# A change to a kernel

A Trainium2 kernel in raw Bass. Each change is traced through the code before it is run; then its result is given, and at the end why.

## The inputs

From the reference program:

~~~python
kernel_name = 'mk_perceiver_d2_seqx_r2_b63b6f'
~~~

The reference program's inputs, by name, type and shape:

~~~text
x: float32 [2, 128, 512]
ctx_1024: float32 [2, 2048, 512]
L0_xattn_Wq: float32 [512, 1024]
L0_xattn_bq: float32 [1024]
L0_xattn_Wk: float32 [512, 1024]
L0_xattn_bk: float32 [1024]
L0_xattn_Wv: float32 [512, 1024]
L0_xattn_bv: float32 [1024]
L0_xattn_Wo: float32 [1024, 512]
L0_xattn_bo: float32 [512]
L0_xattn_ln_gamma: float32 [512]
L0_xattn_ln_beta: float32 [512]
L0_attn_Wq: float32 [512, 512]
L0_attn_Wk: float32 [512, 512]
L0_attn_Wv: float32 [512, 512]
L0_attn_Wo: float32 [512, 512]
L0_attn_Wg: float32 [512, 512]
L0_attn_Wgk: float32 [512, 16]
L0_attn_Wb: float32 [512, 16]
L0_attn_bb: float32 [16]
L0_attn_A_log: float32 [16]
L0_attn_conv_q_w: float32 [512, 4]
L0_attn_conv_k_w: float32 [512, 4]
L0_attn_conv_v_w: float32 [512, 4]
L0_attn_gnorm_w: float32 [32]
L0_attn_dt_bias: float32 [16]
L0_ffn_gate_w: float32 [8, 512]
L0_ffn_w1: float32 [8, 2048, 512]
L0_ffn_w2: float32 [8, 512, 2048]
L0_ffn_w3: float32 [8, 2048, 512]
L1_xattn_Wq: float32 [512, 512]
L1_xattn_Wkv: float32 [64, 512]
L1_xattn_Wc: float32 [512, 512]
L1_attn_Wq: float32 [512, 512]
L1_attn_bq: float32 [512]
L1_attn_Wk: float32 [512, 512]
L1_attn_bk: float32 [512]
L1_attn_Wv: float32 [512, 512]
L1_attn_bv: float32 [512]
L1_attn_Wo: float32 [512, 512]
L1_attn_bo: float32 [512]
L1_ffn_w1_w: float32 [2048, 512]
L1_ffn_w1_s: float32 [2048]
L1_ffn_w2_w: float32 [2048, 512]
L1_ffn_w2_s: float32 [2048]
L1_ffn_h1_w: float32 [2048, 2048]
L1_ffn_h1_s: float32 [2048]
L1_ffn_h2_w: float32 [2048, 2048]
L1_ffn_h2_s: float32 [2048]
L1_ffn_w3_w: float32 [512, 2048]
L1_ffn_w3_s: float32 [512]
~~~

## The kernel

This version passes the check below. Parts that the changes do not touch are left out, as marked.

~~~python
from contextlib import ExitStack
import numpy as np
import concourse.bass as bass
from concourse import mybir
P = 128
B = 2
D = 512
C = D // P
T = B * P
CTX = 2048
KB = CTX // 512
KC = CTX // P
H = 16
PAIRS = H // 2
DK = D // H
TAPS = 4
E = 8
# ... lines 18 to 21 left out
RING = 4
LEVELS = 7
# ... lines 24 to 35 left out
CONST_NAMES = ["ident", "le", "gt", "low0", "low1", "low2", "low3", "low4", "low5", "low6", "up0",
               "ropec", "ropes", "partner", "group", "iota"]
CONST = {n: P * i for i, n in enumerate(CONST_NAMES)}
NCONST = P * len(CONST_NAMES)
# ... lines 40 to 43 left out
COLS = {"x0_bq": (0, PAIRS), "x0_bk": (8, PAIRS), "x0_bv": (16, PAIRS), "convw": (24, 3 * C * TAPS),
# ... lines 45 to 73 left out
def build(nc, x, ctxT, ctx_rows, wq, wk, wv, stream, small, cols, rows, consts, out):
# ... lines 75 to 78 left out
    ds = bass.ds
    with ExitStack() as ctx:
        def sb(name, shape, dt=fp32):
            return ctx.enter_context(nc.sbuf_tensor(name, shape, dt))
        def sem(name):
            return ctx.enter_context(nc.semaphore(name))
        x_res = sb("x_res", [P, B, D])
        xn = sb("xn", [P, B, D])
        xnT = sb("xnT", [P, C, T])
        cst = sb("cst", [P, NCONST])
# ... lines 89 to 99 left out
        epst = sb("epst", [P, 2])
        psum = ctx.enter_context(nc.psum_tensor("psum", [P, 8, 512], fp32))
        def C_(name, w=P):
            return cst[:, CONST[name]:CONST[name] + w]
# ... lines 104 to 106 left out
        def K_(name, i=0, n=1):
            return col[:, COLS[name][0] + i:COLS[name][0] + i + n]
        def S_(name):
            a, w = SMALL[name]
            return sml[:, a:a + C * w].rearrange("p (c n) -> p c n", c=C)
        def view(at, *shape, one_pass=False):
            n = int(np.prod(shape))
            assert at + n <= ARENA, (at, shape)
            if one_pass:
                assert at // ARENA_R == (at + n - 1) // ARENA_R, (at, shape)
                v = arena_r[at // ARENA_R][:, at % ARENA_R:at % ARENA_R + n]
            else:
                v = arena[:, at:at + n]
            if len(shape) == 1:
                return v
            letters = "abcd"[:len(shape)]
            return v.rearrange(f"p ({' '.join(letters)}) -> p {' '.join(letters)}",
                               **dict(zip(letters[:-1], shape[:-1])))
        def block(k):
            return ring[k % RING][:, :].rearrange("p (c n) -> p c n", c=C)
        def per_row(ap, n):
            return ap.unsqueeze(1).to_broadcast([P, n, ap.shape[-1]])
        def per_elem(ap, n):
            return ap.unsqueeze(2).to_broadcast([P, ap.shape[-1], n])
# ... lines 131 to 154 left out
        def need(pe, k, more_rounds=None):
            turn = 16 * (k // RING + 1)
            pe.wait_ge(blk_arrived[k % RING], turn if more_rounds is None else more_rounds * 16 + turn)
        def link(dve, ins, count=[0]):
            count[0] += 1
            ins.then_inc(v_chain, 1)
            dve.wait_ge(v_chain, count[0])
# ... lines 162 to 196 left out
                    last = nc.tensor.transpose(psum[:, b, c * P:(c + 1) * P], xn[:, b, c * P:(c + 1) * P], C_("ident"))
# ... lines 198 to 304 left out
        def unit_pe(pe, bn, j, m, second, pauses):
            n = j + 1
            pe.wait_ge(kq_evac, j * 5 + 5)
            for h in range(2):
# ... lines 309 to 314 left out
                if pauses is NOTHING:
                    if h == 0:
                        pe.wait_ge(head_done, 2 * H - 2)
# ... lines 318 to 327 left out
                        last = nc.tensor.transpose(psum[:, kb, q * P:(q + 1) * P], pbuf[:, kc * P:(kc + 1) * P], C_("ident"))
# ... lines 329 to 342 left out
        def cross0_pe(pe):
# ... lines 344 to 356 left out
            pe.wait_ge(head_done, 2 * H)
# ... lines 358 to 368 left out
        def evac_k_dve(dve, n, hp, kb, place, own_bank):
            dve.wait_ge(kq_filled, n * 5 + (kb + 1))
            nc.vector.tensor_scalar(kT[place][:, kb * 512:(kb + 1) * 512], psum[:, 4 if own_bank else 4 + kb % 2, :],
                                    col[:, ds(hp + COLS["x0_bk"][0], 1)], None, ALU.add).then_inc(kq_evac, 1)
# ... lines 373 to 385 left out
        def unit_dve(dve, b, j, hp, m, second, pauses, hpn, switch=False):
# ... lines 387 to 420 left out
            for h in range(2):
                nc.vector.tensor_scalar(attnT[64 * h:64 * h + 64, ds(hp, 1), b * P:(b + 1) * P],
                                        psum[64 * h:64 * h + 64, 6 + h, 0:P].unsqueeze(1),
                                        col[64 * h:64 * h + 64, ds(hp + COLS["x0_bv"][0], 1)], None, ALU.add).then_inc(head_done, 1)
# ... lines 425 to 436 left out
        def out_std_act(act, b):
            act.wait_ge(x0_var, b + 1)
            nc.scalar.activation(std[:, b:b + 1], mv[:, b, 1:2], ACT.Sqrt, bias=epst[:, 0:1]).then_inc(x0_std, 1)
# ... lines 440 to 465 left out
        def split_wk_act(act, n):
            act.wait_ge(wk_arrived, n * 16 + 16)
            nc.scalar.copy(wk_sb[0], wk_in).then_inc(wk_hi, 1)
        def split_wv_act(act, m):
            act.wait_ge(wv_arrived, m * 16 + 16)
            nc.scalar.copy(wv_sb[0], wv_in).then_inc(wv_hi, 1)
        def split_ctx_act(act, b, kb):
            act.wait_ge(ctx_arrived[kb], b * 16 + 16)
            k = slice(kb * 512, (kb + 1) * 512)
            nc.scalar.copy(cx[0][:, :, k], cx_in[:, :, k]).then_inc(ctx_hi, 1)
        def evac_v_act(act, items, m):
            for item in items:
                if item[0] == "v":
                    i = int(item[1])
                    act.wait_ge(v_filled, m * 8 + (i + 1))
                    nc.scalar.copy(vv[i // 4][:, i % 4 * 2:i % 4 * 2 + 2, :],
                                   psum[:, 7 - i % 2 * 2, :].rearrange("p (q n) -> p q n", q=2)).then_inc(v_evac, 1)
        def unit_act(act, j, m, second, pauses, switch=False):
# ... lines 484 to 490 left out
            for h in range(2):
                u = j * 2 + h
                act.wait_ge(nmax_ready, u * 2 + 2)
                nc.scalar.activation(pbuf, psum[:, 0:KB, :].rearrange("p a n -> p (a n)"), ACT.Exp, bias=nmax[:, 1:2],
                                     scale=0.125, accum_out=rsum[:, 0:1]).then_inc(exp_ready, 1)
# ... lines 496 to 499 left out
                for kb in range(2, 4):
                    act.wait_ge(pT_filled, u * 4 + (kb + 1))
                    nc.scalar.copy(pT[h][:, 4 * kb:4 * kb + 4, :], psum[:, kb, :].rearrange("p (q t) -> p q t", q=4)).then_inc(pT_a, 1)
# ... lines 503 to 520 left out
        BH = B * H
        G8 = BH // 4
        dec = view(0, BH, P)
        etm = dec
        gm = view(4096, BH, P)
        um = gm
        m1 = gm
        pm = view(8192, BH, P)
        at = view(12288, BH, P)
        xi = view(16384, BH, P)
        xt = view(20480, BH, P)
        xpad = view(24576, 3 * C, B, P + TAPS - 1)
        yc = view(24576 + 3 * C * B * (P + TAPS - 1), 3 * C, B, P)
# ... lines 534 to 540 stand in the diff
        qzm = view(20480, B, C, 4, P)
        wmix = view(24576, B, D)
        osb = view(24576 + B * D, B, D)
        osq = view(24576 + 2 * B * D, B, D)
        oT = view(24576 + 3 * B * D, C, T)
        gs = xn
        z = sb("z", [P, B, 2 * H])
        za = sb("za", [P, B, H])
        zl = sb("zl", [P, B, H])
        gdec = sb("gdec", [P, B, H])
        beta = sb("beta", [P, B, H])
        alog = sb("alog", [P, H])
        oss = sb("oss", [P, BH])
        orn = sb("orn", [P, BH])
        mix_proj = sem("mix_proj")
# ... lines 556 to 562 stand in the diff
        conv = sem("conv")
        pad_clear = sem("pad_clear")
        mix_silu = sem("mix_silu")
        sq_ready = sem("sq_ready")
        ss_filled = sem("ss_filled")
        ss_root = sem("ss_root")
        qkn_ready = sem("qkn_ready")
        turn_filled = sem("turn_filled")
        vtok_filled = sem("vtok_filled")
        vtok_ready = sem("vtok_ready")
        gm_ready = sem("gm_ready")
        dec_filled = sem("dec_filled")
        dec_exp = sem("dec_exp")
        masked_ready = sem("masked_ready")
        kk_filled = sem("kk_filled")
# ... lines 578 to 584 stand in the diff
        xx_filled = sem("xx_filled")
        w_filled = sem("w_filled")
        w_ready = sem("w_ready")
        o_filled = sem("o_filled")
        oss_ready = sem("oss_ready")
        oss_root = sem("oss_root")
        on_ready = sem("on_ready")
        oT_filled = sem("oT_filled")
        oT_ready = sem("oT_ready")
        def four(ap, g):
# ... lines 595 to 600 stand in the diff
                need(pe, BLK_MIX + m)
                for cc in range(C):
                    n = C * m + cc
                    for c in range(C):
                        last = nc.tensor.matmul(psum[:, 2 + n // 2, (n % 2) * T:(n % 2) * T + T],
# ... lines 606 to 661 stand in the diff
                        last = nc.tensor.matmul(psum[:, g % 2, i * P:(i + 1) * P], etm[:, 4 * g + i, :],
                                                xi[:, 4 * g + i, :], start=True, stop=True)
# ... lines 664 to 689 stand in the diff
                    last = nc.tensor.matmul(psum[:, 2 + b, h * DK:(h + 1) * DK], pm[:, b * H + h, :],
                                            wmix[:, b, h * DK:(h + 1) * DK], start=True, stop=True)
                last.then_inc(o_filled, 1)
            pe.wait_ge(on_ready, 1)
            for b in range(B):
                for c in range(C):
                    last = nc.tensor.transpose(psum[:, 4 + b, c * P:(c + 1) * P], osb[:, b, c * P:(c + 1) * P], C_("ident"))
                last.then_inc(oT_filled, 1)
# ... lines 698 to 704 left out
        def mixer_act(act):
            norm_act(act, 1)
            act.wait_ge(pad_clear, 1)
            for i in range(3 * C // 2):
                m = i // 2
                if i % 2:
                    act.wait_ge(blk_used, BLK_MIX + m + 1)
                else:
# ... lines 713 to 742 stand in the diff
            act.wait_ge(oss_ready, 1)
            nc.scalar.activation(orn[:, :], oss[:, :], ACT.Sqrt, bias=epst[:, 0:1], scale=1.0 / DK).then_inc(oss_root, 1)
            for b in range(B):
                act.wait_ge(oT_filled, b + 1)
                nc.scalar.copy(oT[:, :, b * P:(b + 1) * P], psum[:, 4 + b, :].rearrange("p (c t) -> p c t", c=C)).then_inc(oT_ready, 1)
# ... lines 748 to 763 stand in the diff
                                    per_row(dtbb, B), ALU.add).then_inc(mix_z, 1)
            dve.wait_ge(mix_z, 1)
            nc.vector.scalar_tensor_tensor(za[:, :, :], z[:, :, 0:H], -1.0, z[:, :, 0:H], ALU.mult, ALU.max).then_inc(mix_z, 1)
# ... lines 767 to 775 stand in the diff
            dve.wait_ge(qkn_ready, 1)
            qk16 = qk.rearrange("p n b t -> p (n b) t")
            y16 = yc_flat[:, 0:2 * C * T].rearrange("p (a n) -> p a n", a=2 * C * B)
            link(dve, nc.vector.tensor_tensor(qk16, y16, per_row(C_("ropec"), 2 * C * B), ALU.mult))
# ... lines 780 to 817 stand in the diff
            link(dve, nc.vector.tensor_copy(osb, psum[:, 2:4, :]))
            link(dve, nc.vector.tensor_tensor(osq, osb, osb, ALU.mult))
            nc.vector.reduce_sum(oss[:, :], q32, AX.X).then_inc(oss_ready, 1)
            dve.wait_ge(oss_root, 1)
            link(dve, nc.vector.reciprocal(orn[:, :], orn[:, :]))
            link(dve, nc.vector.tensor_tensor(o32, o32, per_elem(orn[:, :], DK), ALU.mult))
            link(dve, nc.vector.tensor_tensor(o32, o32, per_row(R_("mix_gnorm"), BH), ALU.mult))
            nc.vector.tensor_tensor(osb, osb, gs[:, :, :], ALU.mult).then_inc(on_ready, 1)
            dve.wait_ge(blk_used, BLK_MIX + 5)
            link(dve, nc.vector.tensor_tensor(x_res[:, :, :], x_res[:, :, :], psum[:, 6:8, :], ALU.add))
# ... lines 828 to 831 left out
        gt = {n: sb("gt_" + n, [P, B, E]) for n in ("abs", "rank", "top1", "top2", "rest", "weight")}
# ... lines 833 to 870 left out
        def experts_pe(pe):
            norm_pe(pe, 2)
            for b in range(B):
                for c in range(C):
                    last = nc.tensor.matmul(psum[:, 6, b * E:(b + 1) * E], xnT[:, c, b * P:(b + 1) * P],
                                            S_("gate")[:, c, :], start=c == 0, stop=c == C - 1)
            last.then_inc(gate_filled, 1)
            pe.wait_ge(chosen_ready, 1)
            chosen = gt["rest"]
            nc.tensor.matmul(psum[:, 7, 0:E], C_("le"), chosen[:, 0, :], start=True, stop=True)
            nc.tensor.matmul(psum[:, 7, E:2 * E], C_("le"), chosen[:, 1, :], start=True, stop=False)
            for o in (E, 2 * E):
                for i, w in enumerate(("le", "gt")):
                    last = nc.tensor.matmul(psum[:, 7, o:o + E], C_(w), chosen[:, 0, :],
                                            start=o == 2 * E and i == 0, stop=o == E and i == 1)
            for i, w in enumerate(("le", "gt")):
# ... lines 887 to 940 left out
                    last = nc.tensor.transpose(psum[:, e // 2, o:o + P], selw[:, b, e, :], C_("ident"))
# ... lines 942 to 964 left out
                    last = nc.tensor.transpose(psum[:, b, c * P:(c + 1) * P], accT[:, c, b * P:(b + 1) * P], C_("ident"))
            last.then_inc(accT_filled, 1)
        def experts_act(act):
            norm_act(act, 2)
            act.wait_ge(gdist_ready, 1)
            nc.scalar.activation(gexp[:, :, :, :], gdist[:, :, :, :], ACT.Exp, scale=-1.0).then_inc(gexp_ready, 1)
            act.wait_ge(overfull_known, 1)
            most = act.value_load(overfull[0:1, 0:1], min_val=0, max_val=T)
            def silus(width, dst):
                with act.Fori(0, E) as e:
                    for u in range(FQ):
                        for f in range(4):
                            up_ready(act, e, u, 0, f)
                            nc.scalar.activation(dst[:, f, :], psum[:, f, 0:width], ACT.Silu).then_inc(silu_ready, 1)
            with act.If(most > P):
                silus(T, hsilu)
            with act.Else():
                for n in range(8):
                    act.wait_ge(xg_filled, n + 1)
                    nc.scalar.copy(xgT[:, n % 4, 4 * (n // 4):4 * (n // 4) + 4, :], bank4(n)).then_inc(xg_ready, 1)
                silus(P, ssilu)
        def gates_dve(dve):
# ... lines 987 to 1011 left out
            tt(g["rest"], g["top1"], g["top2"], ALU.add).then_inc(chosen_ready, 1)
# ... lines 1013 to 1018 left out
            tt(g["weight"], g["top1"], g["top2"], ALU.add).then_inc(acc_upd, 1)
# ... lines 1020 to 1035 left out
        def dense_experts_dve(dve):
            with dve.Fori(0, E) as e:
                dve.wait_ge(acc_upd, e * B + 1)
                nc.vector.tensor_copy(wcur[:, :].unsqueeze(2), gt["weight"][:, :, ds(e, 1)]).then_inc(wcur_ready, 1)
# ... lines 1040 to 1046 left out
                for b in range(B):
                    nc.vector.scalar_tensor_tensor(acc[:, b, :], psum[:, 4 + b, :], wcur[:, b:b + 1], acc[:, b, :],
                                                   ALU.mult, ALU.add).then_inc(acc_upd, 1)
            dve.wait_ge(acc_upd, B * E + 1)
            nc.vector.tensor_tensor(x_res[:, :, :], x_res[:, :, :], acc, ALU.add).then_inc(moe_added, 1)
        def gathered_experts_dve(dve):
            flat = lambda v: v.rearrange("p b e s -> p (b e) s")
            nc.vector.tensor_tensor(flat(sel), per_row(C_("iota"), B * E),
                                    per_elem(posm[:, :, :].rearrange("p b e -> p (b e)"), P), ALU.is_equal).then_inc(sel_ready, 1)
# ... lines 1056 to 1063 left out
            with dve.Fori(0, E) as e:
# ... lines 1065 to 1073 left out
                nc.vector.tensor_tensor(accT.rearrange("p (a c) t -> p a (c t)", a=2), accT.rearrange("p (a c) t -> p a (c t)", a=2),
                                        psum[:, 6:8, :], ALU.add).then_inc(acc_upd, 1)
            dve.wait_ge(accT_filled, 1)
            nc.vector.tensor_tensor(x_res[:, :, :], x_res[:, :, :], psum[:, 0:2, :], ALU.add).then_inc(moe_added, 1)
# ... lines 1078 to 1134 left out
                    last = nc.tensor.transpose(psum[:, 4 + b, c * P:(c + 1) * P], mem[:, b, c * P:(c + 1) * P], C_("ident"))
# ... lines 1136 to 1158 left out
                        last = nc.tensor.transpose(psum[:, 4 * b + j, i * P:(i + 1) * P], la[:, b, 4 * j + i, :], C_("ident"))
# ... lines 1160 to 1174 left out
        def cross1_act(act):
# ... lines 1176 to 1187 left out
            for b in range(B):
                act.wait_ge(la_shift, b + 1)
                nc.scalar.activation(la[:, b, :, :], la[:, b, :, :], ACT.Exp, scale=float(1.0 / np.sqrt(DK).astype(np.float32))).then_inc(la_exp, 1)
            for n in range(B * C):
                act.wait_ge(laT_filled, n + 1)
                nc.scalar.copy(laT[:, n // C, 4 * (n % C):4 * (n % C) + 4, :], bank4(n)).then_inc(laT_ready, 1)
            for b in range(B):
                act.wait_ge(x1o_filled, b + 1)
                nc.scalar.copy(x1oT[:, :, b * P:(b + 1) * P], bank4(b)).then_inc(x1o_ready, 1)
        def cross1_dve(dve):
            norm_dve(dve, 3)
            for b in range(B):
# ... lines 1200 to 1205 left out
                nc.vector.tensor_scalar(pick[b][:, :], at8[b][:, 0:1], b * CTX, None, ALU.add).then_inc(picked, 1)
            dve.wait_ge(mk_filled, 1)
            for b in range(B):
                nc.vector.tensor_tensor(mkz[:, b, :, :], per_row(psum[:, 6, b * P:(b + 1) * P], 4),
                                        per_elem(K_("headmask", 0, 4), P), ALU.mult).then_inc(mkz_ready, 1)
            for b in range(B):
# ... lines 1212 to 1214 left out
                nc.vector.tensor_tensor(la[:, b, :, :], logits, per_elem(lm[:, b, :], P), ALU.subtract).then_inc(la_shift, 1)
            for b in range(B):
# ... lines 1217 to 1219 left out
                nc.vector.tensor_tensor(la[:, b, :, :], la[:, b, :, :], per_elem(ls[:, b, :], P), ALU.mult).then_inc(la_ready, 1)
# ... lines 1221 to 1223 left out
        le = view(3 * C * T, 2, C, T)
# ... lines 1225 to 1237 left out
        def linear_pe(pe):
            norm_pe(pe, 4)
            for m in range(3):
                need(pe, BLK_LIN + m)
                for cc in range(C):
# ... lines 1243 to 1246 left out
                    if cc % 2:
                        last.then_inc(lin_filled if cc == 1 else blk_used, 1)
# ... lines 1249 to 1255 left out
        def linear_act(act):
# ... lines 1257 to 1259 left out
            nc.scalar.activation(le, le, ACT.Exp).then_inc(lexp_ready, 1)
            act.wait_ge(ly_ready, 1)
            nc.scalar.activation(ly, ly, ACT.Gelu_apprx_tanh).then_inc(lgelu, 1)
        def linear_dve(dve):
            norm_dve(dve, 4)
            for m in range(3):
# ... lines 1266 to 1272 left out
                if m == 1:
                    link(dve, ins)
                    nc.vector.tensor_scalar(le, lz[:, 0:2, :, :], 0.0, None, ALU.min).then_inc(lmin_ready, 1)
# ... lines 1276 to 1290 left out
            nc.vector.tensor_tensor(ly, psum[:, 0:2, :], per_row(R_("lin_bo"), B), ALU.add).then_inc(ly_ready, 1)
# ... lines 1292 to 1319 left out
        def split_hi(act, j, reg=None):
# ... lines 1321 to 1328 left out
            nc.scalar.copy(whi[j % 2], ring[k % RING][:, :]).then_inc(w_hi, 1)
        def split_lo(dve, j, reg=None):
            dve.wait_ge(w_hi, j + 1 if reg is None else reg * RING + (j + 1))
            nc.vector.tensor_tensor(wlo[j % 2], ring[(BLK_W12 + j) % RING][:, :], whi[j % 2].bitcast(fp32),
                                    ALU.subtract).then_inc(w_lo, 1)
# ... lines 1334 to 1340 left out
                    last = nc.tensor.transpose(psum[:, b, c * P:(c + 1) * P], xn[:, b, c * P:(c + 1) * P], C_("ident"))
# ... lines 1342 to 1387 left out
        def ffn_scalar(act):
            norm_std_act(act, 5)
            split_hi(act, 1)
            for b in range(B):
                act.wait_ge(xnT_filled, 2 * 5 + b + 1)
                nc.scalar.copy(fxT[0][:, :, b * P:(b + 1) * P], psum[:, b, :].rearrange("p (c t) -> p c t", c=C)).then_inc(fxT_hi, 1)
            for n in range(FC):
# ... lines 1395 to 1398 left out
                nc.scalar.activation(fsilu[:, f, :], psum[:, f, 0:T], ACT.Silu, scale=K_("w1_s", n)).then_inc(ffn_act, 1)
            for layer, (dst, name) in enumerate(((hodd, "h1_s"), (heven, "h2_s"))):
                j0, done = FC // 2 + layer * FC, FC * (layer + 1)
                with act.Fori(0, FC // RING) as it:
                    for s in range(RING):
# ... lines 1404 to 1406 left out
                        nc.scalar.activation(fhid[:, s:s + 1, :], psum[:, 4 + s, 0:T].unsqueeze(1), ACT.Gelu,
                                             scale=col[:, ds(it * RING + (COLS[name][0] + s), 1)]).then_inc(ffn_act, 1)
                        act.wait_ge(ffn_act, it * RING + (done + s + 1))
                        nc.scalar.copy(dst[0][:, ds(it * RING + s, 1), :], fhid[:, s:s + 1, :]).then_inc(ffn_hi, 1)
            for j in (NFFN - 2, NFFN - 1):
                split_hi(act, j)
        def ffn_dve(dve):
            norm_stats_dve(dve, 5)
            split_lo(dve, 1)
            for b in range(B):
                dve.wait_ge(fxT_hi, b + 1)
                nc.vector.tensor_tensor(fxT[1][:, :, b * P:(b + 1) * P], psum[:, b, :].rearrange("p (c t) -> p c t", c=C),
                                        fxT[0][:, :, b * P:(b + 1) * P].bitcast(fp32), ALU.subtract).then_inc(fxT_lo, 1)
            for n in range(FC):
# ... lines 1421 to 1427 left out
                nc.vector.tensor_tensor(heven[1][:, n, :], fhid[:, f, :], heven[0][:, n, :].bitcast(fp32),
                                        ALU.subtract).then_inc(ffn_lo, 1)
            for layer, dst in enumerate((hodd, heven)):
                j0 = FC // 2 + layer * FC
                with dve.Fori(0, FC // RING) as it:
                    for s in range(RING):
                        split_lo(dve, j0 + s + 2, it)
                        dve.wait_ge(ffn_hi, it * RING + (layer * FC + s + 1))
                        nc.vector.tensor_tensor(dst[1][:, ds(it * RING + s, 1), :], fhid[:, s:s + 1, :],
                                                dst[0][:, ds(it * RING + s, 1), :].bitcast(fp32), ALU.subtract).then_inc(ffn_lo, 1)
# ... lines 1438 to 1440 left out
            link(dve, nc.vector.tensor_tensor(fy, psum[:, 0:2, :], per_row(R_("w3_s"), B), ALU.mult))
            nc.vector.tensor_tensor(x_res[:, :, :], x_res[:, :, :], fy, ALU.add).then_inc(x_final, 1)
        block_ = ctx.enter_context(nc.Block())
        @block_.sync
        def _(sp):
            def load_wk(hp):
                sp.dma_start(wk_in, wk[ds(hp, 1)].rearrange("a p (c n) -> p (a c) n", c=C)).then_inc(wk_arrived, 16)
            def load_wq(hp):
                sp.dma_start(wq_sb, wq[ds(hp, 1)].rearrange("a p (c n) -> p (a c) n", c=C)).then_inc(wq_arrived, 16)
            def load_wv(g):
                sp.dma_start(wv_in, wv[ds(g, 1)].rearrange("a p (c n) -> p (a c) n", c=C)).then_inc(wv_arrived, 16)
# ... lines 1452 to 1472 left out
            sp.dma_start(cst[:, :], consts).then_inc(cst_loaded, 16)
# ... lines 1474 to 1495 left out
            with sp.Fori(0, E) as e:
                for i in range(3 * FQ):
                    dma_block(sp, ds(e * 12 + (BLK_MOE + i), 1), BLK_MOE + i, used=e * 12 + (BLK_MOE + i - RING + 1))
            turns = (NBLK - BLK_X1) // RING
            with sp.Fori(0, turns) as i:
                for s in range(RING):
                    dma_block(sp, ds(i * RING + (BLK_X1 + s), 1), BLK_X1 + s, used=i * RING + (BLK_X1 + s - RING + 1))
            for k in range(BLK_X1 + turns * RING, NBLK):
                dma_block(sp, k, k, used=k - RING + 1)
            sp.wait_ge(x_final, 1)
            sp.dma_start(out, x_res[:, :, :]).then_inc(stored, 16)
# ... lines 1507 to 1512 stand in the diff
                    k = slice(kb * 512, (kb + 1) * 512)
                    gp.dma_start(ctxT_sb[b][:, :, k], ctxT[b][:, :, k]).then_inc(ctx_back[b], 16)
            for b in range(B):
                gp.wait_ge(picked, b + 1)
                gp.indirect_dma_start(out=mem[:, b, :], out_offset=None, in_=ctx_rows,
                                      in_offset=bass.IndirectOffsetOnAxis(ap=pick[b][:, :], axis=0)).then_inc(mem_arrived[b], 16)
        @block_.scalar
# ... lines 1520 to 1567 left out
def kernel(**inputs):
# ... lines 1569 to 1572 left out
    wq, wk = [np.stack([_rows_to_partitions(a["L0_xattn_W" + m][:, hp * P:(hp + 1) * P]) for hp in range(PAIRS)])
              for m in "qk"]
    wv = np.stack([_rows_to_partitions(a["L0_xattn_Wv"][:, g * T:(g + 1) * T]) for g in range(PAIRS // 2)])
    convw = np.stack([a[f"L0_attn_conv_{m}_w"].reshape(C, P, TAPS) for m in "qkv"]).transpose(2, 0, 1, 3).reshape(P, -1)
    headmask = (np.arange(P)[:, None] // DK == np.arange(4)[None, :]).astype(f32)
    rank = np.broadcast_to(np.arange(E, 0, -1).astype(f32), (P, E))
    cols = np.concatenate([_columns(a["L0_xattn_bq"]), _columns(a["L0_xattn_bk"]), _columns(a["L0_xattn_bv"]), convw,
                           _columns(a["L1_attn_bq"]), _columns(a["L1_attn_bk"]), _columns(a["L1_attn_bv"])]
                          + [_columns(a[f"L1_ffn_{n}_s"]) for n in ("w1", "w2", "h1", "h2")] + [headmask, rank], axis=1)
# ... lines 1582 to 1602 left out
~~~

## The check

Each version is built for the chip and then run in the instruction-level simulator with its race detector on. The run must end, and the outputs must be finite and agree with the reference within bounds. A version can fail by a data race, a semaphore race, a deadlock, NaN or inf, wrong values, a read of memory that it has not written, or a refusal by the build. The simulator fills memory that was never written with NaN and refuses most reads of bytes that still belong to an earlier tile. The race detector takes semaphore waits and drains, with what follows from them, as order. Queue order serves between TensorE's matmuls and transposes, except in the row-tile case below; on another engine it does not order a compute instruction's write after an earlier compute instruction's read, whatever the distance. It also counts as data races, when nothing orders them, two engines on one PSUM bank and 32-partition quadrant, reads included; two matmuls from different row tiles of one tiling mode into one bank and quadrant; and two Pool instructions in which different Q7 cores both read or both write the same 16 partitions, the cores being counted from each operand's start partition. A wait on an engine's compute instruction covers its earlier compute instructions. Most reads of SBUF or PSUM bytes last written under another tensor's name are refused, padding included.

## Change 1, to the kernel above

~~~diff
--- before.py
+++ after.py
@@ -534,7 +534,7 @@
         yc_flat = view(24576 + 3 * C * B * (P + TAPS - 1), 3 * C * B * P)
         vtok = view(24576 + 3 * C * B * (P + TAPS - 1) + 3 * C * T, B, D)
         sq = view(0, 4, 512)
-        rn = view(4096, 4, 512)
+        rn = view(24576, 4, 512)
         turn = view(8192, 2 * C * B, P)
         qk = view(12288, 2 * C, B, P)
         kz = view(16384, B, C, 4, P)
@@ -556,7 +556,6 @@
         mix_evac = sem("mix_evac")
         mix_gb = sem("mix_gb")
         mix_z = sem("mix_z")
-        mix_za = sem("mix_za")
         mix_zl = sem("mix_zl")
         mix_beta = sem("mix_beta")
         mix_gs = sem("mix_gs")
@@ -578,7 +577,18 @@
         u_ready = sem("u_ready")
         at_filled = sem("at_filled")
         at_ready = sem("at_ready")
-        x_upd = sem("x_upd")
+        xi_upd = sem("xi_upd")
+        xt_filled = sem("xt_filled")
+        xt_upd = sem("xt_upd")
+        xi_g = sem("xi_g")
+        xi_v = sem("xi_v")
+        g_chain = sem("g_chain")
+        dec_beta = sem("dec_beta")
+        kz_ready = sem("kz_ready")
+        qk_ready = sem("qk_ready")
+        qk_filled = sem("qk_filled")
+        pm_ready = sem("pm_ready")
+        pm_masked = sem("pm_masked")
         et_ready = sem("et_ready")
         m1_filled = sem("m1_filled")
         m1_ready = sem("m1_ready")
@@ -595,6 +605,33 @@
             return ap[:, 4 * g:4 * g + 4, :]
         def bank4(i):
             return psum[:, i, :].rearrange("p (a t) -> p a t", a=4)
+        DEC_BANK = (0, 1, 6, 7)
+        def mixer_pool(gp):
+            gp.wait_ge(mix_zl, 1)
+            nc.gpsimd.tensor_scalar(gdec[:, :, :], z[:, :, 0:H], 0.0, None, ALU.max).then_inc(g_chain, 1)
+            gp.wait_ge(g_chain, 1)
+            nc.gpsimd.tensor_tensor(gdec[:, :, :], gdec[:, :, :], zl[:, :, :], ALU.add).then_inc(g_chain, 1)
+            gp.wait_ge(g_chain, 2)
+            nc.gpsimd.scalar_tensor_tensor(gdec[:, :, :], gdec[:, :, :], -1.0, per_row(alog[:, :], B), ALU.mult, ALU.mult).then_inc(g_chain, 1)
+            gp.wait_ge(g_chain, 3)
+            gflat = gdec[:, :, :].rearrange("p b h -> p (b h)")
+            bflat = beta[:, :, :].rearrange("p b h -> p (b h)")
+            for g in range(G8):
+                nc.gpsimd.tensor_tensor(four(gm, g), per_row(C_("le"), 4), per_elem(gflat[:, 4 * g:4 * g + 4], P), ALU.mult).then_inc(gm_ready, 1)
+            gp.wait_ge(mix_beta, 1)
+            for g in range(G8):
+                gp.wait_ge(dec_exp, g + 1)
+                nc.gpsimd.tensor_tensor(four(dec, g), four(dec, g), per_elem(bflat[:, 4 * g:4 * g + 4], P), ALU.mult).then_inc(dec_beta, 1)
+            for g in range(G8 // 2):
+                gp.wait_ge(u_ready, g + 1)
+                if g == 0:
+                    gp.wait_ge(kk_filled, G8)
+                nc.gpsimd.scalar_tensor_tensor(four(xi, g), four(um, g), -1.0, per_row(C_("up0"), 4), ALU.mult, ALU.mult).then_inc(g_chain, 1)
+                gp.wait_ge(g_chain, g + 4)
+                nc.gpsimd.tensor_tensor(four(xi, g), four(xi, g), per_row(C_("ident"), 4), ALU.add).then_inc(xi_g, 1)
+            for g in range(G8):
+                gp.wait_ge(pm_ready, g + 1)
+                nc.gpsimd.tensor_tensor(four(pm, g), four(pm, g), per_row(C_("le"), 4), ALU.mult).then_inc(pm_masked, 1)
         def mixer_pe(pe):
             norm_pe(pe, 1)
             for m in range(3):
@@ -606,56 +643,63 @@
                                                 block(BLK_MIX + m)[:, c, cc * P:(cc + 1) * P], xnT[:, c, :],
                                                 start=c == 0, stop=c == C - 1)
                     last.then_inc(blk_used if cc == C - 1 else mix_proj, 1)
+            pe.wait_ge(mix_evac, 1)
+            for b in range(B):
+                for c in range(C):
+                    last = nc.tensor.matmul(psum[:, 2, b * 2 * H:(b + 1) * 2 * H], xnT[:, c, b * P:(b + 1) * P],
+                                            S_("mix_gb")[:, c, :], start=c == 0, stop=c == C - 1)
+            last.then_inc(mix_gb, 1)
             need(pe, BLK_MIX + 3)
             for b in range(B):
                 for c in range(C):
                     last = nc.tensor.matmul(psum[:, b, :], xnT[:, c, b * P:(b + 1) * P], block(BLK_MIX + 3)[:, c, :],
                                             start=c == 0, stop=c == C - 1)
             last.then_inc(blk_used, 1)
-            pe.wait_ge(mix_evac, 1)
-            for b in range(B):
-                for c in range(C):
-                    last = nc.tensor.matmul(psum[:, 2, b * 2 * H:(b + 1) * 2 * H], xnT[:, c, b * P:(b + 1) * P],
-                                            S_("mix_gb")[:, c, :], start=c == 0, stop=c == C - 1)
-            last.then_inc(mix_gb, 1)
-            pe.wait_ge(mix_silu, 1)
-            for b in range(B):
-                for cc in range(C):
-                    last = nc.tensor.transpose(psum[:, 6 + b, cc * P:(cc + 1) * P], yc[:, 2 * C + cc, b, :], C_("ident"))
-                last.then_inc(vtok_filled, 1)
             pe.wait_ge(sq_ready, 1)
             for i in range(4):
                 last = nc.tensor.matmul(psum[:, 2 + i, :], C_("group"), sq[:, i, :], start=True, stop=True)
             last.then_inc(ss_filled, 1)
+            pe.wait_ge(mix_silu, 2)
+            for b in range(B):
+                for cc in range(C):
+                    last = nc.tensor.transpose(psum[:, 6 + b, cc * P:(cc + 1) * P], yc[:, 2 * C + cc, b, :], C_("ident"))
+                last.then_inc(vtok_filled, 1)
+            pe.wait_ge(vtok_ready, 2)
+            pe.wait_ge(mix_gs, 1)
+            for g in range(G8):
+                pe.wait_ge(gm_ready, g + 1)
+                if g >= 4:
+                    pe.wait_ge(dec_exp, g - 3)
+                nc.tensor.matmul(psum[:, DEC_BANK[g % 4], :], C_("gt"), four(gm, g), start=True, stop=True).then_inc(dec_filled, 1)
             pe.wait_ge(qkn_ready, 1)
             for i in range(4):
                 last = nc.tensor.matmul(psum[:, 2 + i, :], C_("partner"), yc_flat[:, i * 512:(i + 1) * 512],
                                         start=True, stop=True)
             last.then_inc(turn_filled, 1)
-            pe.wait_ge(gm_ready, 1)
-            pe.wait_ge(vtok_ready, 2)
-            pe.wait_ge(mix_gs, 1)
+            pe.wait_ge(dec_exp, G8)
+            pe.wait_ge(kz_ready, 4)
             for g in range(G8):
-                nc.tensor.matmul(psum[:, g, :], C_("gt"), four(gm, g), start=True, stop=True).then_inc(dec_filled, 1)
-            pe.wait_ge(masked_ready, 4)
+                nc.tensor.matmul(psum[:, g, :], qk[:, C + g % C, g // C, :], kz[:, g // C, g % C, :, :],
+                                 start=True, stop=True).then_inc(kk_filled, 1)
             for g in range(G8):
-                b, cc = g // C, g % C
-                if g < 4:
-                    pe.wait_ge(dec_exp, 2 * g + 2)
-                else:
-                    pe.wait_ge(u_ready, 2 * (g - 4) + 2)
-                for i, src in enumerate((kz, qzm)):
-                    nc.tensor.matmul(psum[:, 2 * (g % 4) + i, :], qk[:, C + cc, b, :], src[:, b, cc, :, :],
-                                     start=True, stop=True).then_inc(kk_filled, 1)
-            pe.wait_ge(u_ready, 2 * G8)
-            for g in range(G8):
+                pe.wait_ge(u_ready, g + 1)
                 for i in range(4):
                     last = nc.tensor.transpose(psum[:, g, i * P:(i + 1) * P], um[:, 4 * g + i, :], C_("ident"))
                 last.then_inc(at_filled, 1)
+            for g in range(G8):
+                pe.wait_ge(xi_g if g < G8 // 2 else xi_v, g % (G8 // 2) + 1)
+                pe.wait_ge(at_ready, g + 1)
+                for i in range(4):
+                    last = nc.tensor.transpose(psum[:, g, i * P:(i + 1) * P], xi[:, 4 * g + i, :], C_("ident"))
+                last.then_inc(xt_filled, 1)
+            pe.wait_ge(masked_ready, 2)
+            for g in range(G8):
+                pe.wait_ge(xt_upd, g + 1)
+                nc.tensor.matmul(psum[:, g, :], qk[:, C + g % C, g // C, :], qzm[:, g // C, g % C, :, :],
+                                 start=True, stop=True).then_inc(qk_filled, 1)
             with pe.Fori(0, LEVELS - 1) as l:
                 def merge_first(g):
                     pe.wait_ge(et_ready, l * G8 + (g + 1))
-                    pe.wait_ge(x_upd, l * G8 + (g + 1))
                     if g >= 2:
                         pe.wait_ge(m1_ready, l * G8 + (g - 1))
                     for i in range(4):
@@ -664,26 +708,34 @@
                     last.then_inc(m1_filled, 1)
                 def merge_second(g):
                     pe.wait_ge(m1_ready, l * G8 + (g + 1))
-                    pe.wait_ge(x_upd, l * G8 + (G8 + g - 1 if g >= 2 else g + 7))
+                    pe.wait_ge(xt_upd, l * G8 + (g + 1))
+                    if g >= 2:
+                        pe.wait_ge(xi_upd, l * G8 + (g - 1))
                     for i in range(4):
-                        nc.tensor.matmul(psum[:, 2 + g % 2, i * P:(i + 1) * P], xt[:, 4 * g + i, :],
-                                         m1[:, 4 * g + i, :], start=True, stop=True)
+                        last = nc.tensor.matmul(psum[:, 2 + g % 2, i * P:(i + 1) * P], xt[:, 4 * g + i, :],
+                                                m1[:, 4 * g + i, :], start=True, stop=True)
+                    last.then_inc(xx_filled, 1)
+                def turn_x(g):
+                    pe.wait_ge(xi_upd, l * G8 + (g + 1))
+                    pe.wait_ge(xt_upd, l * G8 + (G8 + g - 1))
                     for i in range(4):
-                        last = nc.tensor.matmul(psum[:, 4 + g % 2, i * P:(i + 1) * P], m1[:, 4 * g + i, :],
-                                                xt[:, 4 * g + i, :], start=True, stop=True)
-                    last.then_inc(xx_filled, 1)
+                        last = nc.tensor.transpose(psum[:, 4 + g % 2, i * P:(i + 1) * P], xi[:, 4 * g + i, :], C_("ident"))
+                    last.then_inc(xt_filled, 1)
                 merge_first(0)
                 merge_first(1)
                 for g in range(G8):
                     merge_second(g)
                     if g + 2 < G8:
                         merge_first(g + 2)
-            pe.wait_ge(x_upd, G8 * LEVELS)
+                    if g >= 1:
+                        turn_x(g - 1)
+                turn_x(G8 - 1)
             for b in range(B):
                 for h in range(H):
                     last = nc.tensor.matmul(psum[:, b, h * DK:(h + 1) * DK], xi[:, b * H + h, :],
                                             vtok[:, b, h * DK:(h + 1) * DK], start=True, stop=True)
                 last.then_inc(w_filled, 1)
+            pe.wait_ge(pm_masked, G8)
             for b in range(B):
                 pe.wait_ge(w_ready, b + 1)
                 for h in range(H):
@@ -713,30 +765,51 @@
                     act.wait_ge(mix_proj, 3 * m + 2)
                 nc.scalar.copy(xpad[:, 2 * i:2 * i + 2, :, TAPS - 1:].rearrange("p n b t -> p (n b) t"),
                                bank4(2 + i)).then_inc(mix_evac, 1)
+            act.wait_ge(conv, 8 * C)
+            nc.scalar.activation(yc_flat[:, 0:2 * C * T], yc_flat[:, 0:2 * C * T], ACT.Silu).then_inc(mix_silu, 1)
+            act.wait_ge(conv, 12 * C)
+            nc.scalar.activation(yc_flat[:, 2 * C * T:], yc_flat[:, 2 * C * T:], ACT.Silu).then_inc(mix_silu, 1)
             act.wait_ge(blk_used, BLK_MIX + 4)
             nc.scalar.activation(gs[:, :, :], psum[:, 0:2, :], ACT.Silu).then_inc(mix_gs, 1)
-            act.wait_ge(conv, 12 * TAPS)
-            nc.scalar.activation(yc_flat, yc_flat, ACT.Silu).then_inc(mix_silu, 1)
+            act.wait_ge(ss_filled, 1)
+            nc.scalar.activation(rn, psum[:, 2:6, :], ACT.Sqrt, bias=epst[:, 1:2]).then_inc(ss_root, 1)
             act.wait_ge(mix_z, 2)
-            nc.scalar.activation(beta[:, :, :], z[:, :, H:], ACT.Sigmoid).then_inc(mix_beta, 1)
             link_a(act, nc.scalar.activation(zl[:, :, :], za[:, :, :], ACT.Exp, scale=-1.0))
             link_a(act, nc.scalar.activation(alog[:, :], R_("mix_alog"), ACT.Exp))
             nc.scalar.activation(zl[:, :, :], zl[:, :, :], ACT.Ln, bias=1.0).then_inc(mix_zl, 1)
+            nc.scalar.activation(beta[:, :, :], z[:, :, H:], ACT.Sigmoid).then_inc(mix_beta, 1)
             for b in range(B):
                 act.wait_ge(vtok_filled, b + 1)
                 nc.scalar.copy(vtok[:, b, :], psum[:, 6 + b, :]).then_inc(vtok_ready, 1)
-            act.wait_ge(ss_filled, 1)
-            nc.scalar.activation(rn, psum[:, 2:6, :], ACT.Sqrt, bias=epst[:, 1:2]).then_inc(ss_root, 1)
             for g in range(G8):
                 act.wait_ge(dec_filled, g + 1)
-                nc.scalar.activation(four(dec, g), bank4(g), ACT.Exp).then_inc(dec_exp, 1)
+                nc.scalar.activation(four(dec, g), bank4(DEC_BANK[g % 4]), ACT.Exp).then_inc(dec_exp, 1)
+            act.wait_ge(qk_ready, 1)
+            for i in range(4):
+                nc.scalar.activation(kz[:, :, :, i, :], qk[:, C:2 * C, :, :].rearrange("p c b t -> p b c t"), ACT.Copy,
+                                     scale=K_("headmask", i)).then_inc(kz_ready, 1)
             for g in range(G8):
                 act.wait_ge(at_filled, g + 1)
                 nc.scalar.copy(four(at, g), bank4(g)).then_inc(at_ready, 1)
+            act.wait_ge(masked_ready, 2)
+            for g in range(G8):
+                act.wait_ge(xt_filled, g + 1)
+                nc.scalar.copy(four(xt, g), bank4(g)).then_inc(xt_upd, 1)
             with act.Fori(0, LEVELS - 1) as l:
-                for g in range(G8):
+                def copy_m1(g):
                     act.wait_ge(m1_filled, l * G8 + (g + 1))
                     nc.scalar.copy(four(m1, g), bank4(g % 2)).then_inc(m1_ready, 1)
+                def copy_xt(g):
+                    act.wait_ge(xt_filled, l * G8 + (G8 + g + 1))
+                    nc.scalar.copy(four(xt, g), bank4(4 + g % 2)).then_inc(xt_upd, 1)
+                copy_m1(0)
+                copy_m1(1)
+                for g in range(G8):
+                    if g + 2 < G8:
+                        copy_m1(g + 2)
+                    if g >= 1:
+                        copy_xt(g - 1)
+                copy_xt(G8 - 1)
             for b in range(B):
                 act.wait_ge(w_filled, b + 1)
                 nc.scalar.copy(wmix[:, b, :], psum[:, b, :]).then_inc(w_ready, 1)
@@ -748,16 +821,17 @@
         def mixer_dve(dve):
             norm_dve(dve, 1)
             nc.vector.memset(xpad[:, :, :, 0:TAPS - 1], 0.0).then_inc(pad_clear, 1)
-            for tap in range(TAPS):
-                for n in range(3 * C):
-                    w = K_("convw", n * TAPS + tap)
-                    src = xpad[:, n, :, tap:tap + P]
-                    if tap == 0:
-                        dve.wait_ge(mix_evac, n // 2 + 1)
-                        nc.vector.tensor_scalar(yc[:, n, :, :], src, w, None, ALU.mult).then_inc(conv, 1)
-                    else:
-                        dve.wait_ge(conv, 12 * (tap - 1) + n + 1)
-                        nc.vector.scalar_tensor_tensor(yc[:, n, :, :], src, w, yc[:, n, :, :], ALU.mult, ALU.add).then_inc(conv, 1)
+            for i in range(3 * C // 2):
+                dve.wait_ge(mix_evac, i + 1)
+                for tap in range(TAPS):
+                    for n in (2 * i, 2 * i + 1):
+                        w = K_("convw", n * TAPS + tap)
+                        src = xpad[:, n, :, tap:tap + P]
+                        if tap == 0:
+                            nc.vector.tensor_scalar(yc[:, n, :, :], src, w, None, ALU.mult).then_inc(conv, 1)
+                        else:
+                            dve.wait_ge(conv, i * 2 * TAPS + 2 * (tap - 1) + n % 2 + 1)
+                            nc.vector.scalar_tensor_tensor(yc[:, n, :, :], src, w, yc[:, n, :, :], ALU.mult, ALU.add).then_inc(conv, 1)
             dve.wait_ge(mix_gb, 1)
             dtbb = row[:, ROWS["mix_dt"][0]:ROWS["mix_dt"][0] + 2 * H]
             nc.vector.tensor_tensor(z[:, :, :], psum[:, 2, 0:B * 2 * H].rearrange("p (b n) -> p b n", b=B),
@@ -767,9 +841,6 @@
             dve.wait_ge(mix_silu, 1)
             qkflat = yc_flat[:, 0:2 * C * T].rearrange("p (a n) -> p a n", a=4)
             nc.vector.tensor_tensor(sq, qkflat, qkflat, ALU.mult).then_inc(sq_ready, 1)
-            dve.wait_ge(mix_zl, 1)
-            link(dve, nc.vector.scalar_tensor_tensor(gdec[:, :, :], z[:, :, 0:H], 0.0, zl[:, :, :], ALU.max, ALU.add))
-            link(dve, nc.vector.scalar_tensor_tensor(gdec[:, :, :], gdec[:, :, :], -1.0, per_row(alog[:, :], B), ALU.mult, ALU.mult))
             dve.wait_ge(ss_root, 1)
             link(dve, nc.vector.reciprocal(rn, rn))
             nc.vector.tensor_tensor(qkflat, qkflat, rn, ALU.mult).then_inc(qkn_ready, 1)
@@ -780,38 +851,33 @@
             dve.wait_ge(turn_filled, 1)
             link(dve, nc.vector.tensor_tensor(turn.rearrange("p (a n) t -> p a n t", a=4), psum[:, 2:6, :].rearrange("p a (n t) -> p a n t", n=4),
                                               C_("ropes").unsqueeze(1).unsqueeze(1).to_broadcast([P, 4, 4, P]), ALU.mult))
-            link(dve, nc.vector.tensor_tensor(qk16, qk16, turn, ALU.add))
-            gflat = gdec[:, :, :].rearrange("p b h -> p (b h)")
-            bflat = beta[:, :, :].rearrange("p b h -> p (b h)")
-            nc.vector.tensor_tensor(gm, per_row(C_("le"), BH), per_elem(gflat, P), ALU.mult).then_inc(gm_ready, 1)
-            for b in range(B):
-                for dst, n0 in ((kz, C), (qzm, 0)):
-                    nc.vector.tensor_tensor(dst[:, b, :, :, :], qk[:, n0:n0 + C, b, :].unsqueeze(2).to_broadcast([P, C, 4, P]),
-                                            K_("headmask", 0, 4).unsqueeze(1).unsqueeze(3).to_broadcast([P, C, 4, P]),
-                                            ALU.mult).then_inc(masked_ready, 1)
-            dve.wait_ge(mix_beta, 1)
-            dve.wait_ge(dec_exp, G8)
-            link(dve, nc.vector.tensor_tensor(dec, dec, per_elem(bflat, P), ALU.mult))
-            link(dve, nc.vector.tensor_tensor(dec, dec, per_row(C_("le"), BH), ALU.mult))
+            nc.vector.tensor_tensor(qk16, qk16, turn, ALU.add).then_inc(qk_ready, 1)
+            dve.wait_ge(qk_ready, 1)
+            for b in range(B):
+                nc.vector.tensor_tensor(qzm[:, b, :, :, :], qk[:, 0:C, b, :].unsqueeze(2).to_broadcast([P, C, 4, P]),
+                                        K_("headmask", 0, 4).unsqueeze(1).unsqueeze(3).to_broadcast([P, C, 4, P]),
+                                        ALU.mult).then_inc(masked_ready, 1)
             for g in range(G8):
-                for i, dst in enumerate((um, pm)):
-                    dve.wait_ge(kk_filled, 2 * g + i + 1)
-                    nc.vector.tensor_tensor(four(dst, g), bank4(2 * (g % 4) + i), four(dec, g), ALU.mult).then_inc(u_ready, 1)
-            dve.wait_ge(u_ready, 2 * G8)
-            link(dve, nc.vector.tensor_tensor(xi, um, per_row(C_("up0"), BH), ALU.mult))
-            link(dve, nc.vector.scalar_tensor_tensor(xi, xi, -1.0, per_row(C_("ident"), BH), ALU.mult, ALU.add))
+                dve.wait_ge(dec_beta, g + 1)
+                dve.wait_ge(kk_filled, g + 1)
+                nc.vector.tensor_tensor(four(um, g), bank4(g), four(dec, g), ALU.mult).then_inc(u_ready, 1)
+            for g in range(G8 // 2, G8):
+                dve.wait_ge(u_ready, g + 1)
+                link(dve, nc.vector.scalar_tensor_tensor(four(xi, g), four(um, g), -1.0, per_row(C_("up0"), 4), ALU.mult, ALU.mult))
+                nc.vector.tensor_tensor(four(xi, g), four(xi, g), per_row(C_("ident"), 4), ALU.add).then_inc(xi_v, 1)
             for g in range(G8):
-                dve.wait_ge(at_ready, g + 1)
-                link(dve, nc.vector.tensor_tensor(four(xt, g), four(at, g), per_row(C_("low0"), 4), ALU.mult))
-                nc.vector.scalar_tensor_tensor(four(xt, g), four(xt, g), -1.0, per_row(C_("ident"), 4), ALU.mult, ALU.add).then_inc(x_upd, 1)
+                dve.wait_ge(qk_filled, g + 1)
+                nc.vector.tensor_tensor(four(pm, g), bank4(g), four(dec, g), ALU.mult).then_inc(pm_ready, 1)
+            dve.wait_ge(at_ready, G8)
+            dve.wait_ge(pm_ready, G8)
+            for g in range(G8):
+                nc.vector.tensor_tensor(four(etm, g), four(at, g), per_row(C_("low1"), 4), ALU.mult).then_inc(et_ready, 1)
             with dve.Fori(0, LEVELS - 1) as l:
-                mask = cst[:, ds(l * P + CONST["low1"], P)]
-                for g in range(G8):
-                    nc.vector.tensor_tensor(four(etm, g), four(at, g), per_row(mask, 4), ALU.mult).then_inc(et_ready, 1)
+                mask = cst[:, ds(l * P + CONST["low2"], P)]
                 for g in range(G8):
                     dve.wait_ge(xx_filled, l * G8 + (g + 1))
-                    nc.vector.tensor_tensor(four(xi, g), four(xi, g), bank4(2 + g % 2), ALU.subtract)
-                    nc.vector.tensor_tensor(four(xt, g), four(xt, g), bank4(4 + g % 2), ALU.subtract).then_inc(x_upd, 1)
+                    nc.vector.tensor_tensor(four(xi, g), four(xi, g), bank4(2 + g % 2), ALU.subtract).then_inc(xi_upd, 1)
+                    nc.vector.tensor_tensor(four(etm, g), four(at, g), per_row(mask, 4), ALU.mult).then_inc(et_ready, 1)
             o32 = osb.rearrange("p b (h d) -> p (b h) d", h=H)
             q32 = osq.rearrange("p b (h d) -> p (b h) d", h=H)
             dve.wait_ge(o_filled, 2)
@@ -1507,6 +1573,7 @@
             sp.wait_ge(stored, 16)
         @block_.gpsimd
         def _(gp):
+            mixer_pool(gp)
             for b in range(B):
                 for kb in range(KB):
                     gp.wait_ge(blk_used, BLK_MOE + 3 * FQ + 9 * (b * KB + kb))
~~~

### Trace

1. The hunks, in order:
 - `rn` moves from arena column 4096 to 24576; `turn`, `qk`, `kz`, `qzm` and `xt` keep their places.
 - `mix_za` and `x_upd` go; `xi_upd`, `xt_filled`, `xt_upd`, `g_chain`, `kz_ready`, `qk_filled`, `pm_ready`, `pm_masked` and others arrive.
 - A new `mixer_pool` handles `gdec`, `gm`, `dec`×beta, `xi` for g 0–3, and the `pm` mask.
 - `mixer_pe`: gate/beta matmul earlier, decay in banks 0,1,6,7, `kz` and `qzm` matmuls split, `turn_x` transposes.
 - `mixer_act`: Silu in halves, `rn` earlier, `kz` masking, `xt` copies.
 - `mixer_dve`: conv by channel pairs, no `gdec`/`gm`, `um` and `pm` apart, `xi` for g 4–7, `etm` one level ahead.
 - `mixer_pool(gp)` is called first on Pool.

2. `rn` over `xpad`. `xpad` holds 12·2·131 = 3144 columns, 24576 to 27720, and `rn` takes 24576 to 26624. Can a conv read be live? Before `rn`, ACT executes `act.wait_ge(conv, 12 * C)`, which is 48. Conv increments 6·2·4 = 48 times, so every `xpad` reader is done.

3. Conv waits. At i=0, tap 1, n=0 the wait is 1; at i=2, tap 2, n=5 it is 16+2+1+1 = 20, the increment of tap 1 for n=5; the last is 40+4+1+1 = 46, tap 2 of n=11. The first Silu waits for 32, which is i=0..3, channels 0–7, exactly `yc_flat[:, 0:2048]`. These counts agree.

4. Early banks. `mix_gb` writes bank 2 after `mix_evac` 1, which is the copy of bank 2. Group sums overwrite banks 2–5 after `sq_ready`; DVE issues sq after reading bank 2, and its conv waited for all six evacuations. `vtok` uses banks 6–7, evacuated by the same six. The decay matmul reuses 0,1,6,7 after `mix_gs`, `vtok_ready` 2 and, for g=4, `dec_exp` 1, which frees bank 0. No conflict is found.

5. Pool operands. `z` and `za` come from DVE before `mix_z` 2, and `zl`, `alog` from ACT before `mix_zl`. `g_chain` reaches 3, then `g + 4` waits for 4..7, one per `xi` multiply. All operands are SBUF and start at partition 0, so each core keeps its own partitions; the Trainium skill's GPSIMD page bars PSUM operands, and there are none. `gdec` has the old formula, and `gm_ready` now counts per g as PE expects.

6. `kz` under `xi`. Both start at 16384 with 4096 columns. Does an `xi` write beat a `kz` read? Pool executes `gp.wait_ge(kk_filled, G8)` at g=0, and DVE's `xi` follows its own wait for `kk_filled` 8. All eight `kz` matmuls precede any `xi` write.

7. `qzm` under `xt`. `xt = view(20480, BH, P)` and `qzm = view(20480, B, C, 4, P)` both cover 20480 to 24576. Group g of `xt` starts at 20480+512g; `qzm[:, g // C, g % C]` starts at 20480 + (4·(g//C) + g%C)·512, the same columns. Does PE read `qzm` before ACT writes `xt`? PE has `pe.wait_ge(xt_upd, g + 1)` and then the matmul on `qzm[:, g // C, g % C, :, :]`. `xt_upd` is incremented by `nc.scalar.copy(four(xt, g), bank4(g))`.
 - g=0: `xt_upd` 1 means columns 20480–20991 already hold X transposed.
 - g=3: `xt_upd` 4, columns 22016–22527 likewise.
 - g=7: `xt_upd` 8, columns 24064–24575.
 ACT's `masked_ready` 2 wait only puts the overwrite after the write of `qzm`. Every `qk_filled` matmul therefore multiplies by `xt`, not masked q, on every schedule.

8. `qk` under `at`. `qk` is at 12288, 2048 columns; its k half, index C to 2C-1, is 13312 to 14336. `at` is also at 12288, and groups 2 and 3 are 13312–14335. Are the copies of `at` before the late read of k? PE waits `at_ready` up to 8 during the `xt` transposes, before the `qk_filled` loop. So the stationary operand `qk[:, C + g % C, g // C, :]` then holds pieces of `at`. In the earlier code both matmuls preceded the `u_ready` 16 wait, so k and `qzm` were alive; the split lost that.

9. Is either clobber unordered, and so a race? For `xt`, DVE's write of `qzm` is ordered by `masked_ready`, and PE's read follows `xt_upd`. For `at`, ACT's copy follows `at_filled`, then `u_ready`, which comes after DVE's `qzm` reads of q; ACT's `kz` reads finished before `kk_filled` through `kz_ready`. The orders are complete and merely the wrong way round. The bytes were written within the same `arena` tensor, so no memory refusal follows from these lines.

10. The merge loop. `et_ready` starts at 8 and grows after each `xi_upd`, so l=1, g=0 waits for 9, with `xi` group 0 updated. `merge_second` at l=0, g=2 waits `xi_upd` 1, freeing bank 2; at l=1, g=0 the earlier `turn_x(7)` waited `xi_upd` 8. `turn_x` at l=0, g=0 waits `xt_upd` 7; at l=1, g=0 it waits 15, which covers group 6 in bank 4; at l=5, g=7 it waits 54. ACT's copies come in PE's order, m1 0, 1, 2, 3, then xt 0, so no cycle shows. At l=5 the mask slice is `low7`'s place, which is `up0`: in bounds, and that `etm` is unused.

11. `pm` tail. DVE writes `pm` over the dead `turn`; Pool masks it after `pm_ready`; PE reads it after `pm_masked` 8. `etm` over `dec` waits `pm_ready` 8. The order holds, but the content is at times xt rather than k times q.

12. Do the bad values stay finite? `at` comes from products with k and exponentials, and `xt` from identity minus masked `um`; all are written and finite. `pm` feeds `o_filled`, normalization, the output projection and `x_res`, so whole attention scores are replaced. Steps 7 and 8 are certain on every schedule, while no race, cycle or unwritten read was found. The forecast is finite but wrong outputs; the remaining doubt is the builder's view of the new Pool instructions.

Verdict before the run: it gives wrong values (chance of passing: 3 in 100).

### Result

The version was refused by the build.

~~~text
ValueError: I-379: Engine Pool is invalid for TensorScalarPtr instruction. Must be DVE. A scalar_tensor_tensor runs only on the Vector engine (DVE), and the compiler refuses the program. Use nc.vector.scalar_tensor_tensor
  line 1667, in kernel: build(nc, *args, out)
  line 1574, in build: @block_.gpsimd
  line 1576, in _: mixer_pool(gp)
  line 615, in mixer_pool: nc.gpsimd.scalar_tensor_tensor(gdec[:, :, :], gdec[:, :, :], -1.0, per_row(alog[:, :], B), ALU.mult, ALU.mult).then_inc(g_chain, 1)
~~~

## Trying a fix

The message names the Pool `scalar_tensor_tensor` that scales `gdec`: the build accepts this form only on DVE. The change moved it to `mixer_pool`, and the same slip stands in the Pool multiply that makes `xi`. A repair that keeps the work on Pool splits both into `tensor_tensor` and `tensor_scalar`, with exact negations; `gdec` then takes four `g_chain` steps, so the `xi` wait becomes `g + 5`.

The refusal hides steps 7 and 8: the `qzm` matmuls come after the copies into `xt` and `at`. They must run before the `um` transposes, each after `u_ready` `g + 1`, and the transposes must wait for `pm_ready` before they reuse the bank. With the matmuls moved, `et_ready` no longer implies the `xt` copies, so PE needs `xt_upd` 8 before the merge loop.

~~~diff
--- before.py
+++ after.py
@@ -613,6 +613,8 @@
             nc.gpsimd.tensor_tensor(gdec[:, :, :], gdec[:, :, :], zl[:, :, :], ALU.add).then_inc(g_chain, 1)
             gp.wait_ge(g_chain, 2)
-            nc.gpsimd.scalar_tensor_tensor(gdec[:, :, :], gdec[:, :, :], -1.0, per_row(alog[:, :], B), ALU.mult, ALU.mult).then_inc(g_chain, 1)
+            nc.gpsimd.tensor_tensor(gdec[:, :, :], gdec[:, :, :], per_row(alog[:, :], B), ALU.mult).then_inc(g_chain, 1)
             gp.wait_ge(g_chain, 3)
+            nc.gpsimd.tensor_scalar(gdec[:, :, :], gdec[:, :, :], -1.0, None, ALU.mult).then_inc(g_chain, 1)
+            gp.wait_ge(g_chain, 4)
             gflat = gdec[:, :, :].rearrange("p b h -> p (b h)")
             bflat = beta[:, :, :].rearrange("p b h -> p (b h)")
@@ -627,7 +629,7 @@
                 if g == 0:
                     gp.wait_ge(kk_filled, G8)
-                nc.gpsimd.scalar_tensor_tensor(four(xi, g), four(um, g), -1.0, per_row(C_("up0"), 4), ALU.mult, ALU.mult).then_inc(g_chain, 1)
-                gp.wait_ge(g_chain, g + 4)
-                nc.gpsimd.tensor_tensor(four(xi, g), four(xi, g), per_row(C_("ident"), 4), ALU.add).then_inc(xi_g, 1)
+                nc.gpsimd.tensor_tensor(four(xi, g), four(um, g), per_row(C_("up0"), 4), ALU.mult).then_inc(g_chain, 1)
+                gp.wait_ge(g_chain, g + 5)
+                nc.gpsimd.tensor_tensor(four(xi, g), per_row(C_("ident"), 4), four(xi, g), ALU.subtract).then_inc(xi_g, 1)
             for g in range(G8):
                 gp.wait_ge(pm_ready, g + 1)
@@ -684,4 +686,9 @@
             for g in range(G8):
                 pe.wait_ge(u_ready, g + 1)
+                pe.wait_ge(masked_ready, 2)
+                nc.tensor.matmul(psum[:, g, :], qk[:, C + g % C, g // C, :], qzm[:, g // C, g % C, :, :],
+                                 start=True, stop=True).then_inc(qk_filled, 1)
+            for g in range(G8):
+                pe.wait_ge(pm_ready, g + 1)
                 for i in range(4):
                     last = nc.tensor.transpose(psum[:, g, i * P:(i + 1) * P], um[:, 4 * g + i, :], C_("ident"))
@@ -693,9 +700,5 @@
                     last = nc.tensor.transpose(psum[:, g, i * P:(i + 1) * P], xi[:, 4 * g + i, :], C_("ident"))
                 last.then_inc(xt_filled, 1)
-            pe.wait_ge(masked_ready, 2)
-            for g in range(G8):
-                pe.wait_ge(xt_upd, g + 1)
-                nc.tensor.matmul(psum[:, g, :], qk[:, C + g % C, g // C, :], qzm[:, g // C, g % C, :, :],
-                                 start=True, stop=True).then_inc(qk_filled, 1)
+            pe.wait_ge(xt_upd, G8)
             with pe.Fori(0, LEVELS - 1) as l:
                 def merge_first(g):
~~~

No printed Pool instruction keeps the refused form, and `g_chain` reaches 4 before the `xi` multiplies bring it to 5 through 8. Both operands of the late product are now read before `at_filled` lets ACT write `at`, and so before `xt`. DVE's `pm` needs only `um` and `qk_filled`, so no cycle forms. `xt_upd` 8 frees all banks for the merge. The doubt left is another build rule, such as for ACT's `Copy` with a column scale. Chance of passing: 80 in 100.

The patched version passed the check.

The run confirms that the patched version builds and passes; it was not run on a chip. The patch cures the fault; no run tested its reordering alone. Only the `gdec` step was split with a `tensor_scalar`: for `xi` the patch uses two `tensor_tensor` instructions, a multiply by `up0` and a subtraction of the product from `ident`. The `pm` multiply reads bank `g` and `dec`, not `um`; it stands behind the `um` and `xi` loops in DVE's queue, and neither of those waits for it, so no cycle forms.

"They must run before the `um` transposes" is too strong: separate columns for `qzm` and k would also keep the values, if the arena has room. The patch also orders more than the shared columns ask: the transposes wait for `pm_ready`, behind DVE's `xi`. Moving DVE's `pm` loop before `xi`, or replacing the single wait for `xt_upd` 8 by one per bank, would loosen this; neither was run.

## Why change 1 failed

The rule comes from the build: an instruction must exist on the engine that issues it, and the fused form is a Vector instruction. Before the change, `nc.vector` issued these steps, and the `up0` multiply was a plain `tensor_tensor`.

For the fault behind the refusal, the rule is that waits make an order without making it the right one: a tile that shares columns with another must be read for the last time before the other is written.

On a chip. The build refuses this version, so no program exists and nothing reaches a chip.

The trace in hindsight. Step 5 went wrong. It checked memory, start partitions ("All operands are SBUF and start at partition 0"), semaphore counts and the `gdec` formula, but it never asked whether Pool takes the instruction. The replaced lines used `nc.vector` for the fused op, while the neighbouring Pool lines use `tensor_scalar` and `tensor_tensor`. The diff alone raised the doubt; the rule itself comes from the message.

Steps 7 and 8 hold by the code, though no run showed their fault by itself, since the build ends earlier. The patched version mends it together with the refusal.

Step 12 named the builder's view of the new Pool instructions only as the remaining doubt and put wrong values first, though a build refusal comes before any run.

To carry over. When a change moves elementwise work from `nc.vector` to `nc.gpsimd`, check each instruction name for that engine, not only its operands' memory and partitions: the build refuses `scalar_tensor_tensor` on Pool.
